# A change to a kernel

A Trainium2 kernel in Tile for eight cores. Each change is traced through the code before it is run; then its result is given, and at the end why.

## The inputs

From the reference program:

~~~python
kernel_name = 'mk_vit_tower_postln_d1_tok_img768_r4_76e0e3'
~~~

The reference program's inputs, by name, type and shape, before any split over the cores:

~~~text
x: bfloat16 [64, 3, 112, 112]
L0_tok_W: bfloat16 [192, 768]
L0_attn_w_attn: bfloat16 [192, 576]
L0_attn_b_attn: bfloat16 [576]
L0_attn_w_proj: bfloat16 [192, 192]
L0_attn_b_proj: bfloat16 [192]
L0_attn_rel_emb: bfloat16 [511, 16]
L0_ffn_Wg: bfloat16 [8, 192]
L0_ffn_bg: bfloat16 [8]
L0_ffn_Wqkv: bfloat16 [576, 192]
L0_ffn_bqkv: bfloat16 [576]
L0_ffn_Wproj: bfloat16 [192, 192]
L0_ffn_bproj: bfloat16 [192]
L0_ffn_A: bfloat16 [8, 16, 192]
L0_ffn_ba: bfloat16 [8, 16]
L0_ffn_Bm: bfloat16 [8, 576, 16]
L0_ffn_bb: bfloat16 [8, 576]
~~~

## The kernel

This version passes the check below.

~~~python
import numpy as np
import ml_dtypes
import concourse.bass as bass
import concourse.tile as tile
from concourse import mybir
BF = mybir.dt.bfloat16
F16 = mybir.dt.float16
F32 = mybir.dt.float32
ACTF = mybir.ActivationFunctionType
ALU = mybir.AluOpType
AX = mybir.AxisListType
T = 49
NP = 4
W = 64
NT = 8 * W
BIG = -1.0e30
def input_shard_spec():
    return {"x": (("core_a", "core_b", "hbm"), None, None, None)}
def _consts():
    p = np.arange(128)
    ident = np.eye(128, dtype=np.float32)
    half = p // 64
    tok = p % 64
    ok = tok < T
    obd = ((half[:, None] == half[None, :]) & ok[:, None] & ok[None, :]).astype(np.float32)
    c = np.arange(32)
    obd32 = ((half[:, None] == (c // 16)[None, :]) & ok[:, None]).astype(np.float32)
    j = np.arange(T)
    i2 = ((tok[:, None] == j[None, :])).astype(np.float32)
    mask_s = np.where(j[None, :] > np.minimum(tok, T - 1)[:, None], BIG, 0.0).astype(np.float32)
    mask_t = np.where((tok[:, None] > j[None, :]) & ok[:, None], BIG, 0.0).astype(np.float32)
    e0 = np.zeros((128, 192), np.float32)
    e1 = np.zeros((128, 192), np.float32)
    e0[np.arange(96), np.arange(96)] = 1
    e1[np.arange(96), 96 + np.arange(96)] = 1
    slot_img = (p // 16) % 2
    sel = np.stack([(slot_img == 0), (slot_img == 1)], 1).astype(np.float32)
    mv4 = np.stack([((p // 16) % 4 == v) for v in range(4)], 1).astype(np.float32)
    sel_h = np.stack([(half == 0), (half == 1)], 1).astype(np.float32)
    sa = np.zeros((128, 128), np.float32)
    sb_ = np.zeros((128, 128), np.float32)
    m = np.arange(64)
    sa[m, (m // 16) * 32 + m % 16] = 1
    sb_[m, (m // 16) * 32 + 16 + m % 16] = 1
    parts = [("sa", sa), ("sb", sb_), ("ident", ident), ("obd", obd), ("obd32", obd32), ("i2", i2), ("mask_s", mask_s),
             ("mask_t", mask_t), ("e0", e0), ("e1", e1), ("sel", sel), ("selh", sel_h), ("mv4", mv4)]
    offs, o = {}, 0
    for n, a in parts:
        offs[n] = (o, a.shape[1])
        o += a.shape[1]
    o += o % 2
    blob = np.zeros((128, o), np.float32)
    for n, a in parts:
        blob[:, offs[n][0]:offs[n][0] + a.shape[1]] = a
    return blob.astype(ml_dtypes.bfloat16), offs
def _ap(t, dims, offset=0):
    a = t
    return bass.AP(tensor=a.tensor, offset=a.offset + offset, ap=[list(a.ap[0])] + [list(d) for d in dims])
def kernel(tc: tile.TileContext, ins: dict, outs: list) -> None:
    nc = tc.nc
    out = outs[0]
    PE, ACT, DVE, POOL = nc.tensor, nc.scalar, nc.vector, nc.gpsimd
    blob, offs = _consts()
    cdram = nc.inline_tensor(blob, name="kconst")
    def cp(eng, o, i):
        if eng is ACT:
            ACT.copy(out=o, in_=i)
        else:
            eng.tensor_copy(out=o, in_=i)
    import contextlib
    with contextlib.ExitStack() as es:
        es.enter_context(nc.allow_low_precision("bf16 kernel"))
        wp = es.enter_context(tc.tile_pool(name="w", bufs=1))
        sb = es.enter_context(tc.tile_pool(name="sb", bufs=2))
        ps = es.enter_context(tc.tile_pool(name="ps", bufs=1, space=bass.MemoryType.PSUM))
        def mm_ps(shape, dt=F32, name="mm"):
            return ps.tile(shape, dt, tag="mm", bufs=4, name=name)
        ACT.preload_act_table_set("natural_log_exp_and_others")
        xs = wp.tile([84, 2, 1792], BF, name="xs")
        xv = ins["x"][:, :, :, :].flatten().rearrange("(h p f) -> p h f", h=2, p=84)
        ws = wp.tile([96, 2, 768], BF, name="ws")
        cs = wp.tile([128, blob.shape[1]], BF, name="cs")
        idt = wp.tile([128, 128], BF, name="idt")
        io, iw = offs["ident"]
        nc.sync.dma_start(out=xs[:, 0, :], in_=xv[:, 0, :])
        nc.scalar.dma_start(out=idt[:], in_=cdram[:, io:io + iw])
        nc.scalar.dma_start(out=ws[:], in_=ins["L0_tok_W"][:, :].rearrange("(c p) d -> p c d", p=96))
        nc.sync.dma_start(out=xs[:, 1, :], in_=xv[:, 1, :])
        def C(n, rows=128):
            if n == "ident":
                return idt[0:rows, :]
            o, w = offs[n]
            return cs[0:rows, o:o + w]
        wa = wp.tile([97, 2, 576], BF, name="wa")
        nc.sync.dma_start(out=wa[0:96, :, :], in_=ins["L0_attn_w_attn"][:, :].rearrange("(c p) o -> p c o", p=96))
        nc.sync.dma_start(out=cs[:], in_=cdram[:, :])
        nc.sync.dma_start(out=wa[96:97, 1, :], in_=ins["L0_attn_b_attn"][:].unsqueeze(0))
        rel = wp.tile([128, 12, 16], BF, name="rel")
        POOL.memset(rel[:], 0.0)
        rv = ins["L0_attn_rel_emb"][0:T - 1, :]
        nc.gpsimd.dma_start(out=rel[1:T, :, :],
                            in_=bass.AP(tensor=rv.tensor, offset=rv.offset, ap=[[16, T - 1], [0, 12], [1, 16]]))
        eb = wp.tile([97, 192], BF, name="eb")
        wdup = wp.tile([64, 3, 192], BF, name="wdup")
        nc.sync.dma_start(out=wdup[:], in_=ins["L0_attn_w_proj"][:, :].rearrange("(g p) c -> p g c", p=64))
        nc.sync.dma_start(out=eb[96:97, :], in_=ins["L0_attn_b_proj"][:].unsqueeze(0))
        wqs = wp.tile([96, 6, 192], BF, name="wqs")
        nc.sync.dma_start(out=wqs[:], in_=ins["L0_ffn_Wqkv"][:, :].rearrange("(k p) c -> p k c", p=96))
        las = wp.tile([128, 192], BF, name="las")
        nc.sync.dma_start(out=las[:], in_=ins["L0_ffn_A"][:, :, :].rearrange("e r c -> (e r) c"))
        wgs = wp.tile([8, 192], BF, name="wgs")
        nc.sync.dma_start(out=wgs[:], in_=ins["L0_ffn_Wg"][:, :])
        bmx = wp.tile([96, 8, 6, 16], BF, name="bmx")
        bmv = ins["L0_ffn_Bm"][:, :, :]
        nc.gpsimd.dma_start(out=bmx[:].rearrange("p e k r -> p (e k) r"),
                            in_=bass.AP(tensor=bmv.tensor, offset=bmv.offset, ap=[[16, 96], [1536, 48], [1, 16]]))
        bms = wp.tile([96, 6, 8, 16], BF, name="bms")
        wq2 = wp.tile([97, 2, 576], BF, name="wq2")
        wg2 = wp.tile([97, 2, 136], BF, name="wg2")
        bm2 = wp.tile([68, 2, 576], BF, name="bm2")
        eb2 = wp.tile([97, 192], BF, name="eb2")
        nc.sync.dma_start(out=wg2[96:97, 1, 0:8], in_=ins["L0_ffn_bg"][:].unsqueeze(0))
        nc.sync.dma_start(out=wg2[96:97, 1, 8:136],
                          in_=ins["L0_ffn_ba"][:, :].rearrange("e r -> (e r)").unsqueeze(0))
        nc.sync.dma_start(out=wq2[96:97, 1, :], in_=ins["L0_ffn_bqkv"][:].unsqueeze(0))
        nc.sync.dma_start(out=bm2[64:68, :, :], in_=ins["L0_ffn_bb"][:, :].rearrange("(h e) o -> e h o", h=2))
        wps = wp.tile([96, 2, 192], BF, name="wps")
        nc.sync.dma_start(out=wps[:], in_=ins["L0_ffn_Wproj"][:, :].rearrange("(k p) c -> p k c", p=96))
        nc.sync.dma_start(out=eb2[96:97, :], in_=ins["L0_ffn_bproj"][:].unsqueeze(0))
        hT = [wp.tile([97, 2, NT], F16, name=f"hT{a}") for a in range(2)]
        hlo = [wp.tile([96, 2, NT], F16, name=f"hlo{a}") for a in range(2)]
        qq = [wp.tile([128 - 64 * g, 4, NT], F16, name=f"qT{g}") for g in range(2)]
        kk = [wp.tile([128 - 64 * g, NT], F16, name=f"kT{g}") for g in range(2)]
        qT, kT = [qq, qq], [kk, kk]
        vb = wp.tile([128, NP, 12, 32], F16, name="vbd")
        vbd = [vb, vb]
        eps = wp.tile([128, 1], F32, name="eps")
        yT = [wp.tile([128, 168], F16, name=f"yT{i}") for i in range(4)]
        id16 = wp.tile([128, 128], F16, name="id16")
        idf = wp.tile([128, 128], F32, name="idf")
        p64 = lambda v: v.rearrange("p (n t) -> p n t", t=W)[:, :, T:W]
        DVE.memset(vb[:], 0.0)
        DVE.memset(hT[0][96:97, 1, :], 1.0)
        DVE.memset(hT[1][96:97, 1, :], 1.0)
        for c in range(2):
            POOL.memset(p64(hT[0][0:96, c, :]), 0.0)
        for g in range(2):
            POOL.memset(p64(qq[g][:].rearrange("p v t -> p (v t)")), 0.0)
        POOL.memset(p64(hlo[0][:].rearrange("p c t -> p (c t)")), 0.0)
        POOL.memset(eps[:], 1e-5)
        for t in yT:
            POOL.memset(t[:, 147:168], 0.0)
        POOL.tensor_copy(out=id16[:], in_=C("ident"))
        POOL.tensor_copy(out=idf[:], in_=C("ident"))
        def toks(v, hf):
            return v[:, hf * 256:hf * 256 + 256].rearrange("p (i t) -> p i t", i=4)[:, :, 0:T]
        def im4(v):
            return v.rearrange("p (i t) -> p i t", i=4)
        wT = wp.tile([128, 6, 192], BF, name="wT")
        for u in range(2):
            wt_ps = mm_ps([128, 3, 192], BF, "wtps")
            for k in range(3):
                for c in range(2):
                    kk = u * 3 + k
                    PE.transpose(wt_ps[:, k, c * 96:(c + 1) * 96], ws[:, c, kk * 128:(kk + 1) * 128],
                                 C("ident")[0:96, 0:96])
            cp(DVE if u else ACT, wT[:, u * 3:u * 3 + 3, :], wt_ps[:])
        xT = wp.tile([128, 2, 2, 3, 196], BF, name="xT")
        for h in range(2):
            for q in range(2):
                x_ps = mm_ps([128, 7, 84], BF, "xps")
                xr = sb.tile([84, 7, 8, 16], BF, name="xr")
                DVE.tensor_copy(out=xr[:], in_=xs[:, h, q * 896:q * 896 + 896].rearrange("p (y w z) -> p w y z", y=8, w=7))
                for w in range(7):
                    PE.transpose(x_ps[:, w, :], xr[:, w, :, :].rearrange("p y z -> p (y z)"),
                                 C("ident")[0:84, 0:84])
                for c in range(3):
                    src = _ap(x_ps[:, 0, :], [[21, 4], [1, 7], [84, 7]], offset=c * 7)
                    cp((ACT, DVE)[(q + c) % 2], xT[:, h, q, c, :].rearrange("p (b y x) -> p b y x", b=4, y=7), src)
            for m in range(2):
                h_ps = mm_ps([96, 196], F32, "hps")
                n = 0
                for c in range(3):
                    for q in range(2):
                        PE.matmul(h_ps[:], lhsT=wT[:, c * 2 + q, m * 96:(m + 1) * 96],
                                  rhs=xT[:, h, q, c, :], start=(n == 0), stop=(n == 5))
                        n += 1
                cp(ACT, toks(hT[0][0:96, m, :], h), im4(h_ps[:]))
                DVE.tensor_tensor(out=toks(hlo[0][:, m, :], h), in0=im4(h_ps[:]), in1=toks(hT[0][0:96, m, :], h),
                                  op=ALU.subtract)
        wpj = [wp.tile([128, 2, 3, 192], BF, name=f"wpj{a}") for a in range(2)]
        mv4 = wp.tile([128, 4], F32, name="mv4")
        POOL.tensor_copy(out=mv4[:], in_=C("mv4"))
        sel32 = wp.tile([128, 2], F32, name="sel32")
        POOL.tensor_copy(out=sel32[:], in_=C("sel"))
        for ii in range(2):
            for g in range(3):
                t_ps = mm_ps([128, 192], F32, "selps")
                PE.matmul(t_ps[:], lhsT=C(("sa", "sb")[ii], 64), rhs=wdup[:, g, :], start=True, stop=True)
                cp((ACT, DVE)[ii], wpj[0][:, ii, g, :], t_ps[:])
        POOL.tensor_copy(out=eb[0:96, :], in_=C("e1", 96))
        POOL.tensor_copy(out=eb2[0:96, :], in_=C("e1", 96))
        def prep2():
            for c in range(2):
                t_ps = mm_ps([96, 576], BF, "wqps")
                for k in range(6):
                    PE.transpose(t_ps[:, k * 96:(k + 1) * 96], wqs[:, k, c * 96:(c + 1) * 96],
                                 C("ident")[0:96, 0:96])
                cp((ACT, DVE)[c], wq2[0:96, c, :], t_ps[:])
            t_ps = mm_ps([96, 2, 136], BF, "wgps")
            for c in range(2):
                PE.transpose(t_ps[:, c, 8:136], las[:, c * 96:(c + 1) * 96], C("ident"))
                PE.transpose(t_ps[:, c, 0:8], wgs[:, c * 96:(c + 1) * 96], C("ident")[0:8, 0:8])
            cp(ACT, wg2[0:96, :, :], t_ps[:])
            POOL.tensor_copy(out=bms[:], in_=bmx[:].rearrange("p e k r -> p k e r"))
            for hf in range(2):
                t_ps = mm_ps([64, 576], BF, "bmps")
                for k in range(6):
                    PE.transpose(t_ps[:, k * 96:(k + 1) * 96],
                                 bms[:, k, hf * 4:hf * 4 + 4, :].rearrange("p e r -> p (e r)"),
                                 C("ident")[0:96, 0:96])
                cp((ACT, DVE)[hf], bm2[0:64, hf, :], t_ps[:])
            wpp = wp.tile([96, 24, 2, 16], BF, name="wpp")
            POOL.tensor_copy(out=wpp[:], in_=wps[:].rearrange("p k c -> p (k c)").rearrange(
                "p (n d) -> p n d", d=16).unsqueeze(2).broadcast_to([96, 24, 2, 16]))
            t_ps = mm_ps([128, 3, 192], BF, "wpps")
            for g in range(3):
                for k in range(2):
                    PE.transpose(t_ps[:, g, k * 96:(k + 1) * 96],
                                 wpp[:, k * 12 + g * 4:k * 12 + g * 4 + 4, :, :].rearrange("p n i d -> p (n i d)"),
                                 C("ident")[0:96, 0:96])
            for ii in range(2):
                DVE.tensor_scalar(out=wpj[1][:, ii, :, :], in0=t_ps[:], scalar1=sel32[:, ii:ii + 1], scalar2=None,
                                  op0=ALU.mult)
        evn = [0]
        def ev():
            evn[0] += 1
            return (ACT, DVE)[evn[0] % 2]
        otile = wp.tile([128, NP, 192], BF, name="otile")
        def attention(a, p, st):
            q, k, h = qT[a], kT[a], hT[a]
            s_ps = ps.tile([128, 2, 512], F32, tag="S", name="s_ps")
            t_ps = ps.tile([128, 2, 512], F32, tag="ST", name="t_ps")
            groups = ((0, 0, 0, 0), (0, 1, 1, 2), (64, 0, 2, 1))
            def blk(t, pos):
                b, c = pos // 2, (pos % 2) * 256
                return t[:, b, c:c + 196]
            def all3(t):
                return _ap(t[:, 0, :], [[256, 3], [1, 196]])
            for r0, ch, pos, grp in groups:
                so = blk(s_ps, pos)
                if a == 0:
                    PE.matmul(so, lhsT=C("ident"), rhs=C("mask_s").unsqueeze(1).broadcast_to([128, 4, T]),
                              start=True, stop=False, skip_group_check=True)
                for v in range(4):
                    for ii in range(2):
                        o = (2 * p + ii) * W
                        PE.matmul(so[64 * ii:64 * ii + 64, v * T:v * T + T],
                                  lhsT=q[ch][r0:r0 + 64, v, o:o + 64], rhs=k[ch][r0:r0 + 64, o:o + T],
                                  start=(a == 1), stop=True, skip_group_check=True)
            nm = sb.tile([128, 12], BF, name="nm")
            DVE.tensor_reduce(out=nm[:].rearrange("p (g v) -> p g v", g=3),
                              in_=all3(s_ps).rearrange("p g (v j) -> p g v j", v=4),
                              axis=AX.X, op=ALU.max, negate=True)
            dd = sb.tile([128, 12, T], BF, name="dd")
            POOL.tensor_tensor(out=dd[:], in0=C("i2").unsqueeze(1).broadcast_to([128, 12, T]),
                               in1=nm[:].unsqueeze(2).broadcast_to([128, 12, T]), op=ALU.mult)
            for r0, ch, pos, grp in groups:
                to = blk(t_ps, pos)
                PE.matmul(to, lhsT=C("obd"), rhs=dd[:, pos * 4:pos * 4 + 4, :].rearrange("p h i -> p (h i)"),
                          start=True, stop=False, skip_group_check=True)
                if a == 0:
                    PE.matmul(to, lhsT=C("ident"), rhs=C("mask_t").unsqueeze(1).broadcast_to([128, 4, T]),
                              start=False, stop=False, skip_group_check=True)
                for ii in range(2):
                    o = (2 * p + ii) * W
                    PE.matmul(to[64 * ii:64 * ii + T, :],
                              lhsT=k[ch][r0:r0 + 64, o:o + T], rhs=q[ch][r0:r0 + 64, :, o:o + T],
                              start=False, stop=True, skip_group_check=True)
            pt = sb.tile([128, 3, 4, T], F16, name="pt")
            ACT.activation(out=pt[:].rearrange("p g v i -> p g (v i)"), in_=all3(t_ps), func=ACTF.Exp, scale=0.25)
            y_ps = mm_ps([128, 294], F32, "yps")
            for r0, ch, pos, grp in groups:
                for v in range(4):
                    PE.matmul(y_ps[32 * v:32 * v + 32, pos * T:pos * T + T], lhsT=vbd[a][:, p, 4 * grp + v, :],
                              rhs=pt[:, pos, v, :], start=True, stop=True)
            for v in range(4):
                PE.matmul(y_ps[32 * v:32 * v + 32, 147:294], lhsT=C("obd32"), rhs=pt[:, :, v, :], start=True, stop=True)
            rs = sb.tile([128, 147], F32, name="rs")
            ACT.activation(out=rs[:], in_=y_ps[:, 147:294], func=ACTF.Ln)
            ACT.activation(out=rs[:], in_=rs[:], func=ACTF.Exp, scale=-1.0)
            y = yT[(a * 4 + p) % 4]
            DVE.tensor_tensor(out=y[:, 0:147], in0=y_ps[:, 0:147], in1=rs[:], op=ALU.mult)
            z_ps = mm_ps([128, 192], F32, "zps")
            ebx = (eb, eb2)[a]
            for ii in range(2):
                o = (2 * p + ii) * W
                zo = z_ps[64 * ii:64 * ii + 64, :]
                PE.matmul(zo, lhsT=h[0:96, 0, o:o + 64], rhs=C("e0", 96), start=True, stop=False)
                PE.matmul(zo, lhsT=h[0:97, 1, o:o + 64], rhs=ebx[:], start=False, stop=False)
                if a == 0:
                    for c in range(2):
                        PE.matmul(zo[:, c * 96:c * 96 + 96], lhsT=hlo[0][:, c, o:o + 64], rhs=C("ident")[0:96, 0:96],
                                  start=False, stop=False, skip_group_check=True)
                for r0, ch, pos, grp in groups:
                    PE.matmul(zo, lhsT=y[:, pos * T:pos * T + 64], rhs=wpj[a][:, ii, grp, :],
                              start=False, stop=(pos == 2))
            st6 = sb.tile([128, 6], F32, name="st6")
            DVE.bn_stats(out=st6[:], in_=z_ps[:])
            mv = sb.tile([128, 2], F32, name="mv")
            DVE.bn_aggr(out=mv[:], in_=st6[:])
            rstd = sb.tile([128, 1], F32, name="rstd")
            ACT.activation(out=rstd[:], in_=mv[:, 1:2], func=ACTF.Ln, bias=eps[:], scale=1.0)
            ACT.activation(out=rstd[:], in_=rstd[:], func=ACTF.Exp, scale=-0.5)
            if a == 0:
                h2 = sb.tile([128, 192], F32, name="h2")
                ho = h2[:]
            else:
                ho = otile[:, p, :]
            DVE.tensor_scalar(out=ho, in0=z_ps[:], scalar1=mv[:, 0:1], scalar2=rstd[:], op0=ALU.subtract,
                              op1=ALU.mult)
            if a == 0:
                x_ps = mm_ps([96, 2, 128], F32, "h2ps")
                for c in range(2):
                    PE.transpose(x_ps[:, c, :], h2[:, c * 96:(c + 1) * 96], idf[:])
                sl = slice(2 * p * W, (2 * p + 2) * W)
                cp(ACT, hT[1][0:96, :, sl], x_ps[:])
                DVE.tensor_tensor(out=hlo[1][:, :, sl], in0=x_ps[:], in1=hT[1][0:96, :, sl], op=ALU.subtract)
        def put_qk(a, hf, g, qk, m_ps):
            n = 128 - 64 * g
            if qk:
                cp(ACT, toks(kT[a][g][:], hf), im4(m_ps[:]))
            elif g == 0:
                for v in range(4):
                    DVE.tensor_scalar(out=toks(qT[a][g][:, v, :], hf), in0=im4(m_ps[:]), scalar1=mv4[0:n, v:v + 1],
                                      scalar2=None, op0=ALU.mult)
            else:
                for v in range(4):
                    ACT.activation(out=toks(qT[a][g][:, v, :], hf), in_=im4(m_ps[:]), func=ACTF.Copy,
                                   scale=mv4[0:n, v:v + 1])
        def put_v(a, p, v_ps):
            cp(ACT, vbd[a][0:T, p, :, 0:16], v_ps[0:T, :].rearrange("p (h d) -> p h d", d=16))
            cp(DVE, vbd[a][64:64 + T, p, :, 16:32], v_ps[64:64 + T, :].rearrange("p (h d) -> p h d", d=16))
        for hf in range(2):
            for g in range(2):
                n = 128 - 64 * g
                for qk in range(2):
                    m_ps = mm_ps([n, 196], F32, "qkps")
                    c0 = qk * 192 + g * 128
                    for c in range(2):
                        PE.matmul(m_ps[:], lhsT=wa[0:96 + c, c, c0:c0 + n], rhs=toks(hT[0][0:96 + c, c, :], hf),
                                  start=(c == 0), stop=(c == 1 and qk == 0))
                    if qk:
                        PE.matmul(m_ps[:], lhsT=rel[:].rearrange("p s d -> p (s d)")[:, 0:n],
                                  rhs=C("ident")[:, 0:T].unsqueeze(1).broadcast_to([128, 4, T]),
                                  start=False, stop=True)
                    put_qk(0, hf, g, qk, m_ps)
            for p in (2 * hf, 2 * hf + 1):
                v_ps = mm_ps([128, 192], F32, "vps")
                for ii in range(2):
                    o = (2 * p + ii) * W
                    for c in range(2):
                        PE.matmul(v_ps[64 * ii:64 * ii + 64, :], lhsT=hT[0][0:96 + c, c, o:o + 64],
                                  rhs=wa[0:96 + c, c, 384:576], start=(c == 0), stop=(c == 1))
                put_v(0, p, v_ps)
            if hf == 0:
                prep2()
            for p in (2 * hf, 2 * hf + 1):
                attention(0, p, None)
        hwT = wp.tile([68, 2, NT], F16, name="hwT")
        for hf in range(2):
            h = hT[1]
            for p in (2 * hf, 2 * hf + 1):
                g_ps = mm_ps([128, 136], F32, "gps")
                for ii in range(2):
                    o = (2 * p + ii) * W
                    for c in range(2):
                        PE.matmul(g_ps[64 * ii:64 * ii + 64, :], lhsT=h[0:96 + c, c, o:o + 64],
                                  rhs=wg2[0:96 + c, c, :], start=(c == 0), stop=False, skip_group_check=True)
                    for c in range(2):
                        PE.matmul(g_ps[64 * ii:64 * ii + 64, 0:8], lhsT=hlo[1][:, c, o:o + 64],
                                  rhs=wg2[0:96, c, 0:8], start=False, stop=(c == 1), skip_group_check=True)
                m8 = sb.tile([128, 8], F32, name="m8")
                DVE.max(out=m8[:], in_=g_ps[:, 0:8])
                lm = sb.tile([128, 8], F32, name="lm")
                DVE.tensor_scalar(out=lm[:], in0=g_ps[:, 0:8], scalar1=m8[:, 0:1], scalar2=None, op0=ALU.subtract)
                ex = sb.tile([128, 8], F32, name="ex")
                sm = sb.tile([128, 1], F32, name="sm")
                ACT.activation(out=ex[:], in_=lm[:], func=ACTF.Exp, accum_out=sm[:])
                mk = sb.tile([128, 8], F32, name="mk")
                DVE.scalar_tensor_tensor(out=mk[:], in0=g_ps[:, 0:8], scalar=m8[:, 1:2], in1=ex[:],
                                         op0=ALU.is_ge, op1=ALU.mult)
                ri = sb.tile([128, 1], F32, name="ri")
                DVE.reciprocal(out=ri[:], in_=sm[:])
                hw = sb.tile([128, 2, 68], F16, name="hw")
                DVE.tensor_scalar(out=hw[:, :, 64:68], in0=mk[:].rearrange("p (h e) -> p h e", h=2),
                                  scalar1=ri[:], scalar2=2.0, op0=ALU.mult, op1=ALU.mult)
                for e2 in range(2):
                    DVE.tensor_tensor(out=hw[:, e2, 0:64].rearrange("p (e r) -> p e r", r=16),
                                      in0=g_ps[:, 8 + 64 * e2:72 + 64 * e2].rearrange("p (e r) -> p e r", r=16),
                                      in1=hw[:, e2, 64:68].unsqueeze(2).broadcast_to([128, 4, 16]), op=ALU.mult)
                x_ps = mm_ps([68, 2, 128], F16, "hwps")
                for c in range(2):
                    PE.transpose(x_ps[:, c, :], hw[:, c, :], id16[:])
                cp(ev(), hwT[:, :, 2 * p * W:(2 * p + 2) * W], x_ps[:])
            for g in range(2):
                n = 128 - 64 * g
                for qk in range(2):
                    m_ps = mm_ps([n, 196], F32, "qkps")
                    c0 = qk * 192 + g * 128
                    for c in range(2):
                        PE.matmul(m_ps[:], lhsT=wq2[0:96 + c, c, c0:c0 + n], rhs=toks(h[0:96 + c, c, :], hf),
                                  start=(c == 0), stop=False)
                    for c in range(2):
                        PE.matmul(m_ps[:], lhsT=bm2[:, c, c0:c0 + n], rhs=toks(hwT[:, c, :], hf),
                                  start=False, stop=(c == 1))
                    put_qk(1, hf, g, qk, m_ps)
            for p in (2 * hf, 2 * hf + 1):
                v_ps = mm_ps([128, 192], F32, "v2ps")
                for ii in range(2):
                    o = (2 * p + ii) * W
                    for c in range(2):
                        PE.matmul(v_ps[64 * ii:64 * ii + 64, :], lhsT=h[0:96 + c, c, o:o + 64],
                                  rhs=wq2[0:96 + c, c, 384:576], start=(c == 0), stop=False)
                    for c in range(2):
                        PE.matmul(v_ps[64 * ii:64 * ii + 64, :], lhsT=hwT[:, c, o:o + 64],
                                  rhs=bm2[:, c, 384:576], start=False, stop=(c == 1))
                put_v(1, p, v_ps)
            for p in (2 * hf, 2 * hf + 1):
                attention(1, p, None)
        every = wp.tile([128, 8, NP, 192], BF, name="every")
        with tc.collective(replica_groups=[list(range(8))], shared_outs=[every[:]], sems=1) as cc:
            (recv,) = cc.sems
            cc.remote_dma_broadcast_einops(every[:], otile[:], remote_sem=recv, repeat="R p a f -> S p R a f")
            cc.wait_inc(recv, 16, acquire=[every[:]])
        ov = out[:, :, :].rearrange("(r a i) t e -> i t (r a) e", a=NP, i=2)
        for ii in range(2):
            eng = (nc.sync, nc.scalar)[ii]
            eng.dma_start(out=ov[ii], in_=every[64 * ii:64 * ii + T, :, :, :].rearrange("p r a f -> p (r a) f"))
~~~

## The check

Each version is built for the chip and then run in the instruction-level simulator with its race detector on. The run must end, and the outputs must be finite and agree with the reference within bounds. A version can fail by a data race, a semaphore race, a deadlock, NaN or inf, wrong values, a read of memory that it has not written, or a refusal by the build. The simulator fills memory that was never written with NaN and refuses most reads of bytes that still belong to an earlier tile. Tile gives a tile its slot at its first write; tiles of one tag take their slots in the order in which the code first writes them, while other ready work may be reordered; a deadlock over slots is found when the kernel is built.

## Change 1, to the kernel above

~~~diff
--- before.py
+++ after.py
@@ -247,17 +247,18 @@
                 return t[:, b, c:c + 196]
             def all3(t):
                 return _ap(t[:, 0, :], [[256, 3], [1, 196]])
-            for r0, ch, pos, grp in groups:
-                so = blk(s_ps, pos)
-                if a == 0:
-                    PE.matmul(so, lhsT=C("ident"), rhs=C("mask_s").unsqueeze(1).broadcast_to([128, 4, T]),
-                              start=True, stop=False, skip_group_check=True)
+            if a == 0:
+                for pos in (0, 1, 2):
+                    PE.matmul(blk(s_ps, pos), lhsT=C("ident"), rhs=C("mask_s").unsqueeze(1).broadcast_to([128, 4, T]),
+                              start=(pos != 1), stop=False, skip_group_check=True)
+            for gs in ((groups[0], groups[2]), (groups[1],)):
                 for v in range(4):
-                    for ii in range(2):
-                        o = (2 * p + ii) * W
-                        PE.matmul(so[64 * ii:64 * ii + 64, v * T:v * T + T],
-                                  lhsT=q[ch][r0:r0 + 64, v, o:o + 64], rhs=k[ch][r0:r0 + 64, o:o + T],
-                                  start=(a == 1), stop=True, skip_group_check=True)
+                    for r0, ch, pos, grp in gs:
+                        for ii in range(2):
+                            o = (2 * p + ii) * W
+                            PE.matmul(blk(s_ps, pos)[64 * ii:64 * ii + 64, v * T:v * T + T],
+                                      lhsT=q[ch][r0:r0 + 64, v, o:o + 64], rhs=k[ch][r0:r0 + 64, o:o + T],
+                                      start=(a == 1 and v == 0 and pos != 1), stop=True, skip_group_check=True)
             nm = sb.tile([128, 12], BF, name="nm")
             DVE.tensor_reduce(out=nm[:].rearrange("p (g v) -> p g v", g=3),
                               in_=all3(s_ps).rearrange("p g (v j) -> p g v j", v=4),
@@ -265,18 +266,20 @@
             dd = sb.tile([128, 12, T], BF, name="dd")
             POOL.tensor_tensor(out=dd[:], in0=C("i2").unsqueeze(1).broadcast_to([128, 12, T]),
                                in1=nm[:].unsqueeze(2).broadcast_to([128, 12, T]), op=ALU.mult)
-            for r0, ch, pos, grp in groups:
-                to = blk(t_ps, pos)
-                PE.matmul(to, lhsT=C("obd"), rhs=dd[:, pos * 4:pos * 4 + 4, :].rearrange("p h i -> p (h i)"),
-                          start=True, stop=False, skip_group_check=True)
-                if a == 0:
-                    PE.matmul(to, lhsT=C("ident"), rhs=C("mask_t").unsqueeze(1).broadcast_to([128, 4, T]),
-                              start=False, stop=False, skip_group_check=True)
-                for ii in range(2):
-                    o = (2 * p + ii) * W
-                    PE.matmul(to[64 * ii:64 * ii + T, :],
-                              lhsT=k[ch][r0:r0 + 64, o:o + T], rhs=q[ch][r0:r0 + 64, :, o:o + T],
-                              start=False, stop=True, skip_group_check=True)
+            if a == 0:
+                for pos in (0, 1, 2):
+                    PE.matmul(blk(t_ps, pos), lhsT=C("ident"), rhs=C("mask_t").unsqueeze(1).broadcast_to([128, 4, T]),
+                              start=(pos != 1), stop=False, skip_group_check=True)
+            for pos in (0, 1, 2):
+                PE.matmul(blk(t_ps, pos), lhsT=C("obd"), rhs=dd[:, pos * 4:pos * 4 + 4, :].rearrange("p h i -> p (h i)"),
+                          start=(a == 1 and pos != 1), stop=False, skip_group_check=True)
+            for gs in ((groups[0], groups[2]), (groups[1],)):
+                for r0, ch, pos, grp in gs:
+                    for ii in range(2):
+                        o = (2 * p + ii) * W
+                        PE.matmul(blk(t_ps, pos)[64 * ii:64 * ii + T, :],
+                                  lhsT=k[ch][r0:r0 + 64, o:o + T], rhs=q[ch][r0:r0 + 64, :, o:o + T],
+                                  start=False, stop=True, skip_group_check=True)
             pt = sb.tile([128, 3, 4, T], F16, name="pt")
             ACT.activation(out=pt[:].rearrange("p g v i -> p g (v i)"), in_=all3(t_ps), func=ACTF.Exp, scale=0.25)
             y_ps = mm_ps([128, 294], F32, "yps")
@@ -293,18 +296,17 @@
             DVE.tensor_tensor(out=y[:, 0:147], in0=y_ps[:, 0:147], in1=rs[:], op=ALU.mult)
             z_ps = mm_ps([128, 192], F32, "zps")
             ebx = (eb, eb2)[a]
-            for ii in range(2):
-                o = (2 * p + ii) * W
-                zo = z_ps[64 * ii:64 * ii + 64, :]
-                PE.matmul(zo, lhsT=h[0:96, 0, o:o + 64], rhs=C("e0", 96), start=True, stop=False)
-                PE.matmul(zo, lhsT=h[0:97, 1, o:o + 64], rhs=ebx[:], start=False, stop=False)
-                if a == 0:
-                    for c in range(2):
-                        PE.matmul(zo[:, c * 96:c * 96 + 96], lhsT=hlo[0][:, c, o:o + 64], rhs=C("ident")[0:96, 0:96],
-                                  start=False, stop=False, skip_group_check=True)
-                for r0, ch, pos, grp in groups:
-                    PE.matmul(zo, lhsT=y[:, pos * T:pos * T + 64], rhs=wpj[a][:, ii, grp, :],
-                              start=False, stop=(pos == 2))
+            sl = slice(2 * p * W, (2 * p + 2) * W)
+            PE.matmul(z_ps[:], lhsT=h[0:96, 0, sl], rhs=C("e0", 96), start=True, stop=False, skip_group_check=True)
+            PE.matmul(z_ps[:], lhsT=h[0:97, 1, sl], rhs=ebx[:], start=False, stop=False, skip_group_check=True)
+            if a == 0:
+                for c in range(2):
+                    PE.matmul(z_ps[:, c * 96:c * 96 + 96], lhsT=hlo[0][:, c, sl], rhs=C("ident")[0:96, 0:96],
+                              start=False, stop=False, skip_group_check=True)
+            for r0, ch, pos, grp in groups:
+                for ii in range(2):
+                    PE.matmul(z_ps[64 * ii:64 * ii + 64, :], lhsT=y[:, pos * T:pos * T + 64], rhs=wpj[a][:, ii, grp, :],
+                              start=False, stop=(pos == 2), skip_group_check=True)
             st6 = sb.tile([128, 6], F32, name="st6")
             DVE.bn_stats(out=st6[:], in_=z_ps[:])
             mv = sb.tile([128, 2], F32, name="mv")
@@ -323,7 +325,6 @@
                 x_ps = mm_ps([96, 2, 128], F32, "h2ps")
                 for c in range(2):
                     PE.transpose(x_ps[:, c, :], h2[:, c * 96:(c + 1) * 96], idf[:])
-                sl = slice(2 * p * W, (2 * p + 2) * W)
                 cp(ACT, hT[1][0:96, :, sl], x_ps[:])
                 DVE.tensor_tensor(out=hlo[1][:, :, sl], in0=x_ps[:], in1=hT[1][0:96, :, sl], op=ALU.subtract)
         def put_qk(a, hf, g, qk, m_ps):
@@ -357,11 +358,9 @@
                     put_qk(0, hf, g, qk, m_ps)
             for p in (2 * hf, 2 * hf + 1):
                 v_ps = mm_ps([128, 192], F32, "vps")
-                for ii in range(2):
-                    o = (2 * p + ii) * W
-                    for c in range(2):
-                        PE.matmul(v_ps[64 * ii:64 * ii + 64, :], lhsT=hT[0][0:96 + c, c, o:o + 64],
-                                  rhs=wa[0:96 + c, c, 384:576], start=(c == 0), stop=(c == 1))
+                for c in range(2):
+                    PE.matmul(v_ps[:], lhsT=hT[0][0:96 + c, c, 2 * p * W:(2 * p + 2) * W],
+                              rhs=wa[0:96 + c, c, 384:576], start=(c == 0), stop=(c == 1))
                 put_v(0, p, v_ps)
             if hf == 0:
                 prep2()
@@ -372,14 +371,13 @@
             h = hT[1]
             for p in (2 * hf, 2 * hf + 1):
                 g_ps = mm_ps([128, 136], F32, "gps")
-                for ii in range(2):
-                    o = (2 * p + ii) * W
-                    for c in range(2):
-                        PE.matmul(g_ps[64 * ii:64 * ii + 64, :], lhsT=h[0:96 + c, c, o:o + 64],
-                                  rhs=wg2[0:96 + c, c, :], start=(c == 0), stop=False, skip_group_check=True)
-                    for c in range(2):
-                        PE.matmul(g_ps[64 * ii:64 * ii + 64, 0:8], lhsT=hlo[1][:, c, o:o + 64],
-                                  rhs=wg2[0:96, c, 0:8], start=False, stop=(c == 1), skip_group_check=True)
+                sl = slice(2 * p * W, (2 * p + 2) * W)
+                for c in range(2):
+                    PE.matmul(g_ps[:], lhsT=h[0:96 + c, c, sl], rhs=wg2[0:96 + c, c, :],
+                              start=(c == 0), stop=False, skip_group_check=True)
+                for c in range(2):
+                    PE.matmul(g_ps[:, 0:8], lhsT=hlo[1][:, c, sl], rhs=wg2[0:96, c, 0:8],
+                              start=False, stop=(c == 1), skip_group_check=True)
                 m8 = sb.tile([128, 8], F32, name="m8")
                 DVE.max(out=m8[:], in_=g_ps[:, 0:8])
                 lm = sb.tile([128, 8], F32, name="lm")
@@ -417,14 +415,12 @@
                     put_qk(1, hf, g, qk, m_ps)
             for p in (2 * hf, 2 * hf + 1):
                 v_ps = mm_ps([128, 192], F32, "v2ps")
-                for ii in range(2):
-                    o = (2 * p + ii) * W
-                    for c in range(2):
-                        PE.matmul(v_ps[64 * ii:64 * ii + 64, :], lhsT=h[0:96 + c, c, o:o + 64],
-                                  rhs=wq2[0:96 + c, c, 384:576], start=(c == 0), stop=False)
-                    for c in range(2):
-                        PE.matmul(v_ps[64 * ii:64 * ii + 64, :], lhsT=hwT[:, c, o:o + 64],
-                                  rhs=bm2[:, c, 384:576], start=False, stop=(c == 1))
+                sl = slice(2 * p * W, (2 * p + 2) * W)
+                for c in range(2):
+                    PE.matmul(v_ps[:], lhsT=h[0:96 + c, c, sl], rhs=wq2[0:96 + c, c, 384:576],
+                              start=(c == 0), stop=False)
+                for c in range(2):
+                    PE.matmul(v_ps[:], lhsT=hwT[:, c, sl], rhs=bm2[:, c, 384:576], start=False, stop=(c == 1))
                 put_v(1, p, v_ps)
             for p in (2 * hf, 2 * hf + 1):
                 attention(1, p, None)
~~~

### Trace

1. The diff, hunk by hunk.
 - Scores, `s_ps` (tag "S", bufs 1, two banks): the masks move to the front with `start=(pos != 1)`. The q·k matmuls run as `(groups[0], groups[2])` and then `(groups[1],)`, with `start=(a == 1 and v == 0 and pos != 1)`.
 - Transposed scores, `t_ps` (tag "ST", bufs 1, two banks): mask first, then `obd`, then k·q, with one start per bank.
 - `z_ps` (tag "mm"): the h, `ebx` and `hlo` matmuls span 128 partitions through `sl`; the y matmuls keep `ii`.
 - `sl` inside `attention` is defined earlier.
 - `vps`, `gps`, `v2ps`: two 64-column stationary loads become one of 128.
 - No semaphore, pool or DMA is altered.

2. Geometry of `s_ps`. `blk` uses `b, c = pos // 2, (pos % 2) * 256`. So pos 0 is bank 0, columns 0–195; pos 1 is bank 0, columns 256–451; pos 2 is bank 1, columns 0–195. In fp32, pos 1 ends at byte 1808 of 2048, inside its bank. pos 0 and pos 1 share bank 0, and the Trainium skill's PSUM page states that a first matmul clears the written-bits of the whole 2 KiB bank in the quadrants it writes. Each start flag therefore has to be walked.

3. `s_ps`, a = 0. The mask at pos 0 has start True and M = 128: all four quadrants of bank 0 are cleared, columns 0–195 are overwritten and their bits set. The mask at pos 1 has start False and finds its bits clear, so it overwrites and sets columns 256–451. The mask at pos 2 clears and writes bank 1. Every later q·k matmul has start False, since `a == 1` is false, and adds to its mask. No start follows in either bank, so nothing already accumulated loses its bits.

4. `s_ps`, a = 1. First trip, v = 0: pos 0, ii 0 starts on partitions 0–63 and clears quadrants 0 and 1 of bank 0; ii 1 clears quadrants 2 and 3. pos 2 does the same in bank 1. Middle trip, v = 2: columns 98–146, start False, bits clear, overwrite. At v = 3 columns 147–195 behave alike. Then `groups[1]` writes pos 1 with start False for v = 0..3: columns 256–451 of bank 0 have been clear since v = 0, so each block overwrites, and the last trip ends at column 451. Every block is written exactly once, so the old scores from a = 0 or an earlier p do not leak in.

5. Could pos 1 be issued before the clearing matmul of pos 0? The column ranges are disjoint, and `qT` for g = 1 is written by ACT while g = 0 is written by DVE, so the operands could be ready in the other order. Both writers are TensorE instructions on one tile and one bank, and such pairs are held in queue order; the skill's TensorE page says matmuls start and complete in program order. Slot allocation adds no freedom here, because all of them write one already allocated tile. What remains is reliance on the scheduler keeping same-bank TensorE order. The previous code needed that order too: `start=True` of pos 1 in `t_ps` had to come after the accumulation of pos 0.

6. Row tiles. `groups[0]` and `groups[1]` use rows 0–63; `groups[2]` uses rows 64–127. Interleaving `groups[0]` with `groups[2]` puts two row tiles next to each other on the array, and the PSUM page warns about different row tiles in one bank. Here rows 0–63 write only bank 0 and rows 64–127 write only bank 1, for both `s_ps` and `t_ps`. `groups[1]`, coming after `groups[2]`, returns to bank 0. The K = 128 masks occupy all rows, so they leave no free row group for a neighbour. The pairing is conflict-free.

7. `t_ps`. For a = 0 the masks set pos 0, 1 and 2 as in step 3; `obd` has `start=(a == 1 and pos != 1)`, False, and adds; k·q adds on partitions 64ii to 64ii+48. For a = 1, `obd` at pos 0 clears bank 0 and writes, pos 1 overwrites on clear bits, pos 2 clears bank 1. k·q then finds set bits everywhere in its columns and accumulates. Does adding the mask before `obd` alter the values? Unmasked entries receive 0.0 from `mask_t`; masked ones hold about −1e30, into which nm and k·q vanish in either order, and `Exp` gives 0.

8. Early first write of `t_ps`. The a = 0 masks need only constants, so `t_ps` may take its slot before `nm` exists. It waits only for the previous `t_ps` reader, the `Exp` into `pt`. That reader depends on earlier work alone, so no cycle forms. The first-write order in tag "mm" (`yps`, `zps`, `h2ps`) is unchanged.

9. `z_ps`. `sl` covers columns 128p to 128p+127; p = 0 gives 0–127, p = 3 gives 384–511, inside NT = 512. Both images 2p and 2p+1 are adjacent, so partition 64ii+t is token t of image ii, as before. The first matmul starts on all four quadrants across 192 columns; `ebx` (K = 97) adds; `hlo[0]` adds by halves; y adds on 64-partition halves, where bits are set. The operands are [96,128] or [97,128] against 192 columns: legal sizes. `skip_group_check=True` stands on all of these, so the mixed output extents raise no group check.

10. Are all 128 stationary columns written? `hT[0]` and `hlo[0]` have their pads set by `POOL.memset(p64(...))` and tokens by the patch loop; row 96 of chunk 1 is memset to 1.0. `hT[1]` and `hlo[1]` get all 128 columns from `x_ps`. `hwT` gets its full slice from `cp(ev(), hwT[:, :, 2 * p * W:(2 * p + 2) * W], x_ps[:])`. The union of the two old reads equals each new read.

11. `vps` and `v2ps`. One accumulation group over one identical output: start at c = 0, stop at the last matmul. `put_v` reads partitions 0–48 and 64–112, still produced. In `gps` the `hlo[1]` matmuls add on columns 0–7 with bits set, and the group check is skipped as it was.

12. Names. `attention` assigns its own `sl` before `z_ps`, and the a = 0 tail uses the same value. The outer `sl` is rebound per p before each use; the q/k code uses `toks`. `o` is still defined inside each loop that reads it. The collective and the output stores are untouched.

13. Weighing. No trip finds a lost partial sum, an unwritten operand, a bank shared between row tiles or a slot cycle. The riskiest new access is pos 1 with start False in bank 0 for a = 1; it is closed by `start=(a == 1 and v == 0 and pos != 1)` firing for pos 0 on both `ii` halves, ahead of it in the TensorE queue. The residue is a reordering by the scheduler, which would give wrong values. The forecast is a pass.

Verdict before the run: it passes the check (chance of passing: 90 in 100).

### Result

The version passed the check.

## Why change 1 passed

A near version produced NaN or inf:

~~~text
concourse.bass_interp.WorkerFailure: Worker process crashed during simulation: 1 (exit code 1), 2 (exit code 1), 3 (exit code 1), 4 (exit code 1), 5 (exit code 1), 6 (exit code 1), 7 (exit code 1), 8 (exit code 1)
Worker 1 raised bass_rust.NonfiniteError: dt.float32@t_ps_891_set:[[1024, 128], [256, 3], [1, 196]]_acted has 4108 nonfinite elements, 5.45812074829932%
(The other workers' errors are in this exception's `raised`, and on stderr.)
~~~

From that version to this one:

~~~diff
--- before.py
+++ after.py
@@ -251,5 +251,5 @@
                 for pos in (0, 1, 2):
                     PE.matmul(blk(s_ps, pos), lhsT=C("ident"), rhs=C("mask_s").unsqueeze(1).broadcast_to([128, 4, T]),
-                              start=True, stop=False, skip_group_check=True)
+                              start=(pos != 1), stop=False, skip_group_check=True)
             for gs in ((groups[0], groups[2]), (groups[1],)):
                 for v in range(4):
@@ -259,5 +259,5 @@
                             PE.matmul(blk(s_ps, pos)[64 * ii:64 * ii + 64, v * T:v * T + T],
                                       lhsT=q[ch][r0:r0 + 64, v, o:o + 64], rhs=k[ch][r0:r0 + 64, o:o + T],
-                                      start=(a == 1), stop=True, skip_group_check=True)
+                                      start=(a == 1 and v == 0 and pos != 1), stop=True, skip_group_check=True)
             nm = sb.tile([128, 12], BF, name="nm")
             DVE.tensor_reduce(out=nm[:].rearrange("p (g v) -> p g v", g=3),
@@ -270,8 +270,8 @@
                 for pos in (0, 1, 2):
                     PE.matmul(blk(t_ps, pos), lhsT=C("ident"), rhs=C("mask_t").unsqueeze(1).broadcast_to([128, 4, T]),
-                              start=True, stop=False, skip_group_check=True)
+                              start=(pos != 1), stop=False, skip_group_check=True)
             for pos in (0, 1, 2):
                 PE.matmul(blk(t_ps, pos), lhsT=C("obd"), rhs=dd[:, pos * 4:pos * 4 + 4, :].rearrange("p h i -> p (h i)"),
-                          start=(a == 1), stop=False, skip_group_check=True)
+                          start=(a == 1 and pos != 1), stop=False, skip_group_check=True)
             for gs in ((groups[0], groups[2]), (groups[1],)):
                 for r0, ch, pos, grp in gs:
~~~

The change splits the `s_ps` loop and the `t_ps` loop into phases, so all starts in a bank now run before the accumulation that needs their bits. The easiest place to break is bank 0 of `t_ps`, which holds pos 0 and pos 1. The Trainium skill's PSUM page states the deciding rule: a start clears the written-bits of the whole bank in the quadrants it writes, and a later non-start matmul overwrites where the bit is clear.

`start=(a == 1 and pos != 1)` on the `obd` matmul keeps it right for a = 1. Pos 0 clears once, pos 1 overwrites on clear bits, and k·q then adds to both.

The near version had `start=(a == 1)`. For a = 1 pos 1 cleared pos 0's bits, so k·q at pos 0 overwrote the `obd` term carrying `nm`, and `Exp` ran on scores without the maximum subtracted. The message agrees: the activation result of `t_ps` has 4108 nonfinite of 75264 elements (128 × 3 × 196), fewer than the 25088 of pos 0. It does not name a; a = 1 is likely. For a = 0 the near version lost the mask in pos 0 of both `s_ps` and `t_ps`, which by reading gives finite wrong values. The original loop finished each pos before the next start.

On a chip. No chip run of this version is shown, and a pass in the simulator leaves that open.

The trace in hindsight. The forecast was right. Steps 3 and 7 decided it: they walk the starts of bank 0 and show that none falls between a partial sum and its next addition. No step that bears on the result is false. In step 9 the operand sizes "against 192 columns" hold only for `h`: `hlo[0]` meets 96 columns, and the y operands are [128,64].

Recounted: pos 1 ends at 452 × 4 = 1808 bytes, v = 2 covers columns 98–146, and p = 3 covers 384–511.

Step 13 singles out `s_ps` for a = 1, where each block is written once and nothing accumulates; the failure shown by the near version lies in `t_ps`, which step 7 closes. The pass settles for the simulator the doubt of step 5, that pos 1 might be issued before the clearing matmul of pos 0.

To carry over. When a loop over accumulation groups that share a PSUM bank is split into phases, check that each bank and quadrant gets one start, ahead of every partial sum there, and that later groups' first writes find their bits clear.
